# A change to a kernel

A Trainium2 kernel in raw Bass. Each change is traced through the code before it is run; then its result is given, and at the end why.

## The inputs

From the reference program:

~~~python
kernel_name = 'mk_gnn_preln_d4_gnn_r16_3c1c4b'
~~~

The reference program's inputs, by name, type and shape:

~~~text
x: float32 [3125, 128]
src: int32 [100000]
dst: int32 [100000]
edge_type_16: int32 [100000]
edge_weight: float32 [100000]
L0_gnn_W1: float32 [128, 128]
L0_gnn_a_src1: float32 [4, 32]
L0_gnn_a_dst1: float32 [4, 32]
L0_gnn_b1: float32 [128]
L0_gnn_W2: float32 [128, 128]
L0_gnn_a_src2: float32 [4, 32]
L0_gnn_a_dst2: float32 [4, 32]
L0_gnn_b2: float32 [128]
L1_gnn_weights: float32 [4, 128, 128]
L2_gnn_Wself1: float32 [128, 128]
L2_gnn_Wneigh1: float32 [128, 128]
L2_gnn_b1: float32 [128]
L2_gnn_Wself2: float32 [128, 128]
L2_gnn_Wneigh2: float32 [128, 128]
L2_gnn_b2: float32 [128]
L2_gnn_Wself3: float32 [128, 128]
L2_gnn_Wneigh3: float32 [128, 128]
L2_gnn_b3: float32 [128]
L2_gnn_Wskip1: float32 [128, 128]
L2_gnn_Wskip2: float32 [128, 128]
L2_gnn_g1: float32 [128]
L2_gnn_beta1: float32 [128]
L2_gnn_g2: float32 [128]
L2_gnn_beta2: float32 [128]
L2_gnn_g3: float32 [128]
L2_gnn_beta3: float32 [128]
L2_gnn_a1: float32 []
L2_gnn_a2: float32 []
L2_gnn_a3: float32 []
L3_gnn_edge_emb_W: float32 [16, 32]
L3_gnn_msg_W: float32 [128, 160]
L3_gnn_msg_b: float32 [128]
L3_gnn_upd_W: float32 [128, 128]
L3_gnn_upd_b: float32 [128]
L3_gnn_ln_g: float32 [128]
L3_gnn_ln_b: float32 [128]
~~~

## The kernel

This version passes the check below. Parts that the changes do not touch are left out, as marked.

~~~python
from contextlib import ExitStack
import concourse.bass as bass
from concourse import mybir
F32 = mybir.dt.float32
BF16 = mybir.dt.bfloat16
I32 = mybir.dt.int32
ALU = mybir.AluOpType
ACT = mybir.ActivationFunctionType
AX = mybir.AxisListType
N = 3125
D = 128
E = 100000
HEADS = 4
HC = D // HEADS
TYPES = 16
TYPE_ROWS = 96
TYPE_BITS = 8
TYPE_STEP = 256
TP = 128
NT = 25
CH = 7
CW = 448
NP = CH * CW
AQ = 4
AW = NP // AQ
AH = AW // 2
# ... lines 27 to 35 left out
ROUNDS = 120
GA, GB2, GH = 4, 8, 4
# ... lines 38 to 40 left out
PAIR = GA + GB2
RING = 3
# ... lines 43 to 86 left out
def turns(eng, first, last, per, body, order=None, ordered=0, after=None):
# ... lines 88 to 102 left out
def halves(eng, body):
    for t in (0, slice(1, NT - 1), NT - 1):
# ... lines 105 to 111 left out
def group(i, g):
    return slice(g * i, g * i + g) if isinstance(i, int) else bass.ds(i * g, g)
class EdgeSteps:
    def __init__(self, g, areas, dt, upto, ones, loaded, rows, eq_done, summed, targets, copied, added, border_added, carried):
        self.g, self.upto, self.ones = g, upto, ones
        self.loaded, self.rows, self.eq_done, self.summed = loaded, rows, eq_done, summed
# ... lines 118 to 134 left out
def graph_layers(nc, x, src, dst, etype, eweight, W1, as1, ad1, b1, W2, as2, ad2, b2, LW,
                 Wself1, Wneigh1, sb1, Wself2, Wneigh2, sb2, Wself3, Wneigh3, sb3, Wskip1, Wskip2,
                 g1, beta1, g2, beta2, g3, beta3, a1, a2, a3, embW, msgW, msgb, updW, updb, lng, lnb,
                 out):
    with ExitStack() as ctx:
# ... lines 140 to 142 left out
        def S(name):
            if name not in sems:
                sems[name] = ctx.enter_context(nc.semaphore(name))
            return sems[name]
# ... lines 147 to 153 left out
        table_d = nc.dram_tensor("message_table", [NP, D], F32).ap()
        turned_d = nc.dram_tensor("types_and_sources", [TURNED, TP], BF16).ap()
        part_d = nc.dram_tensor("paired_edges", [TP * RW2, 2], I32).ap()
        rows_d = nc.dram_tensor("logit_rows", [2 * HEADS, NT * TP], F32).ap()
        parts_d = nc.dram_tensor("logit_row_parts", [3, 2 * NT * TP], BF16).ap()
        rec_d = nc.dram_tensor("sorted_edges", [TP * NCH, 2], I32).ap()
        fm = sb("feature_major", [128, 9 * NP])
        def arr(k):
            return fm[:, k * NP:(k + 1) * NP]
        X, Dinv, H, Sf, Df, P0, P1, P2, P3 = (arr(k) for k in range(9))
# ... lines 164 to 169 left out
        NM = sb("node_major", [TP, NT, D])
        edges = sb("edges", [TP, 3, EC], I32)
# ... lines 172 to 182 left out
        def col(name):
            if name not in col_at:
                col_at[name] = len(col_at)
                assert len(col_at) <= 64
            return cols[:, col_at[name]:col_at[name] + 1]
        s8 = sb("s8", [TP, NT * HEADS])
        s2 = sb("s2", [TP, NT * HEADS])
        s1 = sb("s1", [TP, NT * HEADS])
        d1 = sb("d1", [TP, HEADS * NT])
        logit = [sb(f"logit_columns{k}", [TP, HEADS * NT]) for k in range(2)]
        loops = sb("loop_counts", [TS, 2, NT])
        selectors = sb("attention_columns", [128, 2 * HEADS])
# ... lines 195 to 200 stand in the diff
        hp = [tiles[:, 3 * NP + s * 256:3 * NP + (s + 1) * 256].rearrange("p (g n) -> p g n", g=2) for s in range(3)]
        den = sb("attention_sum", [128, AW])
        def accs(q):
            a = P2[:, 2 * AW:4 * AW] if q < 2 else fm[:, 3 * NP:3 * NP + 2 * AW]
            return a.rearrange("p (g n) -> p g n", g=2)
        rows = fm[0:TP, 3 * NP:7 * NP].rearrange("p (s k h n) -> p s k h n", s=2, k=2, h=HEADS)
        parts = [rows[:, s, 1, 0, :].bitcast(BF16).rearrange("p (h n) -> p h n", h=2) for s in range(2)]
# ... lines 208 to 233 left out
        idx = sb("target", [TP, 2, GB], I32)
        same = sb("same_key", [TP, 2, GB])
        wrec = sb("copies_then_records", [TP, 2 * NCH])
        rec = wrec[:, :].bitcast(I32).rearrange("p (c k) -> p c k", k=2)
# ... lines 238 to 241 left out
        place_slot = sb("place_slot", [TP, 2, GB], I32)
        rec_slot = sb("record_slot", [TP, 2, GB, 2], I32)
        totals, prefix, chunks, starts = (sb(f"bucket_{n}", [TP, NT]) for n in ("totals", "prefix", "chunks", "starts"))
        chunks_i = sb("bucket_chunks_i", [TP, NT], I32)
        tile_at = sb("tile_of_chunk", [1, NCH], I32)
        lane_row = sb("lane_row", [TP, TP])
# ... lines 248 to 267 left out
        pair_chunks_i = s2[0:COPIES, 0:NT].bitcast(I32)
# ... lines 269 to 271 left out
        part = P1[:, 0:2 * NB].bitcast(I32).rearrange("p (c k) -> p c k", k=2)
        lane = edge_words[:, 0:PAIR * ROUNDS].bitcast(F32).rearrange("p (i j) -> p i j", j=PAIR)
        offset_at = P0[0:1, 0:(ROUNDS + 1) * OFFSETS].bitcast(I32)
# ... lines 275 to 277 left out
        ring_words = PAIR * TP + GB2 * TP + PAIR * TP // 2
        def ring(s, first, n):
            return tiles[0:TP, s * ring_words + first:s * ring_words + first + n]
        hot = [ring(s, 0, PAIR * TP).rearrange("p (b n) -> p b n", n=TP) for s in range(RING)]
        src_hot = [ring(s, PAIR * TP, GB2 * TP).rearrange("p (b n) -> p b n", n=TP) for s in range(RING)]
        type_hot = [ring(s, (PAIR + GB2) * TP, PAIR * TP // 2)[0:TYPE_ROWS].bitcast(BF16).rearrange("p (b n) -> p b n", n=TP)
                    for s in range(RING)]
        msg = [Sf[:, s * GA * TP:(s + 1) * GA * TP].rearrange("p (b n) -> p b n", n=TP) for s in range(GATHERED)]
        pair_rows = [P2[:, s * GB2 * TP:(s + 1) * GB2 * TP].bitcast(BF16).rearrange("p (k n) -> p k n", k=2) for s in range(RING)]
        type_rows = [P3[0:TYPE_ROWS, s * GA * TP // 2:(s + 1) * GA * TP // 2].bitcast(BF16) for s in range(RING)]
        bent = [P3[:, (RING * GA // 2 + s * GH) * TP:(RING * GA // 2 + (s + 1) * GH) * TP].rearrange("p (b n) -> p b n", n=TP)
                for s in range(2)]
        type_sums = [H[:, s * GA * TP:(s + 1) * GA * TP] for s in range(RING)]
        type_rest, type_id = den[0:TYPE_ROWS, 512:640], den[0:TYPE_ROWS, 704:705]
        type_stack = den[0:TYPE_ROWS, 640:704].bitcast(BF16)
# ... lines 293 to 304 left out
        PS = ctx.enter_context(nc.psum_tensor("PS", [128, CH + 1, 512], F32))
        BIG, SM = PS[:, 0:CH, :], PS[:, CH, :]
        big = BIG[:, :, 0:CW]
# ... lines 308 to 317 left out
        kinks = [PS[:, 4 + 2 * h:6 + 2 * h, 0:AH] for h in range(2)]
# ... lines 319 to 324 left out
        def chunk(a, b):
            return a[:, b * CW:(b + 1) * CW]
# ... lines 327 to 340 left out
        asel, adel = mat("asel"), mat("adel")
        weT = sb("weT", [32, D])
        type_part = sb("type_part", [TYPE_ROWS, D])
# ... lines 344 to 356 left out
        def _(sp):
# ... lines 358 to 366 left out
            sp.dma_start(rec_d.rearrange("(p c) k -> p (c k)", p=TP), Dinv[:, 0:2 * NCH].bitcast(I32)).then_inc(S("records_cleared"), 16)
            sp.dma_start(part_d.rearrange("(p c) k -> p (c k)", p=TP), Dinv[:, 0:2 * RW2].bitcast(I32)).then_inc(S("records_cleared"), 16)
# ... lines 369 to 478 left out
            def load_types(i):
                sp.dma_start(type_rows[i % RING], turned_d[i * GA:(i + 1) * GA, :].rearrange("c p -> (c p)").unsqueeze(0)
                             .to_broadcast([TYPE_ROWS, GA * TP])).then_inc(S(f"types_in{i % RING}"), 16)
                sp.dma_start(pair_rows[i % RING], turned_d[NA:NA + 2 * NB, :].rearrange("(k c) p -> k c p", k=2)[:, i * GB2:(i + 1) * GB2, :].rearrange("k c p -> k (c p)").unsqueeze(0)
                             .to_broadcast([TP, 2, GB2 * TP])).then_inc(S(f"types_in{i % RING}"), 16)
# ... lines 484 to 492 left out
            for i in range(RING, ROUNDS):
                sp.wait_ge(S("hots_made"), i - RING + 1)
# ... lines 495 to 503 left out
        def _(pool):
# ... lines 505 to 574 left out
            nc.gpsimd.dma_start(wrec[:, :].bitcast(I32), rec_d.rearrange("(p c) k -> p (c k)", p=TP)).then_inc(S("records_loaded"), 16)
# ... lines 576 to 593 left out
            for i in range(ROUNDS):
                if i >= GATHERED:
                    pool.wait_ge(S("scattered"), i - GATHERED + 2)
                    pool.nop(nofuse=True)
                for a in range(GA):
                    nc.gpsimd.indirect_dma_start(
                        out=msg[i % GATHERED][:, a, :], out_offset=None, in_=table_d,
                        in_offset=bass.IndirectOffsetOnAxis(ap=rec[:, i * GA + a, 0:1], axis=0)).then_inc(S(f"gathered{i % GATHERED}"), 16)
        @block.tensor
        def _(pe):
            pe.nop().then_inc(S("tile_free"), 3)
            pe.nop().then_inc(S("hp_free"), 3)
            def mm(out_ap, lhsT, rhs, start=True, stop=True):
                return nc.tensor.matmul(out_ap, lhsT, rhs, start=start, stop=stop)
# ... lines 608 to 636 left out
            def key_rows(i, s, e, before=None):
# ... lines 638 to 643 left out
                last.then_inc(S(e.rows), 1)
# ... lines 645 to 684 left out
            def chunk_rows():
                pe.wait_ge(S("spare_inputs_made"), 2)
                mm(SM[0:COPIES, 400:401], row_upto, row_total).then_inc(S("spare_results_made"), 1)
                before_group("spare_results_read", 2, 1, 4)
            RANK_TILES = [t for t in range(12, NT) if t % 4 < 2]
            def rank_round(t, b):
# ... lines 691 to 696 left out
                mm(SM[:, 0:MC], picked[:, i, 0:1].to_broadcast([COPIES, TP]), base_parts, False, True).then_inc(S("spare_results_made"), 1)
# ... lines 698 to 730 left out
            def degree(t, u):
# ... lines 732 to 734 left out
                for b in half_banks[u]:
                    w = min(512, NP - b * 512)
                    last = mm(BIG[:, b, 0:w], ones_m[0:n, :], copy_out[u][0:n, b * 512 - HALF[u].start:b * 512 - HALF[u].start + w],
# ... lines 738 to 753 left out
            for layer in range(2):
                W = mat("W1") if layer == 0 else mat("W2")
                if layer == 0:
                    layer_norm(0)
                    pe.wait_ge(S("bucket_totals"), 1)
                    mm(SM[:, 448:448 + NT], upto[:, :], totals[:, :])
                    mm(SM[:, 480:480 + NT], ones_m, totals[:, :]).then_inc(S("bucket_sums"), 1)
# ... lines 761 to 767 left out
                for t in range(NT):
                    n = rows_of(t)
                    last = mm(SM[0:n, 2 * HEADS * t:2 * HEADS * (t + 1)], H[:, t * TP:t * TP + n], selectors[:, :])
# ... lines 771 to 792 left out
                for t in range(NT):
# ... lines 794 to 796 left out
                    for h in range(HEADS):
                        last = nc.tensor.transpose(BIG[0:n, t % CH, h * TP:(h + 1) * TP],
# ... lines 799 to 804 left out
                def add_row(m, t, h):
                    n = rows_of(t)
                    pe.wait_ge(S("kink_made"), t * 2 + (2 * NT * m + h + 1))
                    for u in range(2):
                        last = nc.tensor.matmul(kinks[h][0:n, u, :], ones_b[:, 0:n], parts[m % 2][:, h, u * AH:(u + 1) * AH],
                                                start=False, stop=True, skip_group_check=True)
                    last.then_inc(S("row_added"), 1)
                def attend(m, t, c, k, g):
# ... lines 813 to 819 left out
                    for u in range(2):
                        for e in range(2):
                            last = mm(acc[g][u][64 * e:64 * e + 64], hp[c % 3][0:n, g, 64 * e:64 * e + 64],
                                      U[c % 3][0:n, 2 * g + e, u * AH:(u + 1) * AH], first, stop)
                    if g:
                        last.then_inc(S("hp_free"), 1)
                    elif stop:
                        last.then_inc(S("pair_summed"), 1)
# ... lines 828 to 834 stand in the diff
                for h in range(2):
                    add_row(first_m, 0, h)
                for q in range(AQ):
                    m = first_m + q
                    def body(t, c, k):
                        last = isinstance(t, int) and t == NT - 1
# ... lines 841 to 850 left out
            def turn_parameters():
                for k in range(3):
                    mm(SM[:, 400 + k:401 + k], mean_m, col(f"sb{k + 1}"))
# ... lines 854 to 858 left out
            pe.wait_ge(S("w_copied"), 1)
            for k in range(3):
                aggregate(k)
            for b in range(CH):
                pe.wait_ge(S("krylov_last"), b + 1)
                for k in range(3):
                    mm(big[:, b, :], mat(f"LW{k}"), chunk(V[k], b), k == 0, False)
            pe.wait_ge(S("last_scaled"), 1)
            for b in range(CH):
                mm(big[:, b, :], mat("LW3"), chunk(P1, b), False, True).then_inc(S("lanczos_out"), 1)
            def type_products():
                pe.wait_ge(S("group_copied"), NG * 3)
                mm(SM[0:TYPE_ROWS, 0:D], embT, weT[:, :], True, False)
                mm(SM[0:TYPE_ROWS, 0:D], ones_m[0:1, 0:TYPE_ROWS], msgb_row[:, :], False, True).then_inc(S("types_made"), 1)
            layer_norm(2, type_products)
            pe.wait_ge(S("types_copied"), 1)
            for j in range(3):
                aggregate(3 + j)
                def variance(b):
                    pe.wait_ge(S("sage_square"), CH * j + b + 1)
                    mm(big[:, b, :], mean_m, chunk(P3, b)).then_inc(S("sage_var"), 1)
                for b in range(CH):
                    pe.wait_ge(S("sage_agg"), CH * j + b + 1)
                    mm(big[:, b, :], mat(f"Wself{j + 1}"), chunk(SIN[j], b), True, False)
                    mm(big[:, b, :], mat(f"Wneigh{j + 1}"), chunk(P0, b), False, True).then_inc(S("sage_out"), 1)
# ... lines 884 to 887 left out
                if j < 2:
                    for b in range(CH):
                        pe.wait_ge(S("sage_log"), CH * j + b + 1)
                        last = mm(big[:, b, :], mat(f"Wskip{j + 1}"), chunk(H, b), True, j == 0)
                        if j:
                            last = mm(big[:, b, :], ident, chunk(Sf, b), False, True)
                        last.then_inc(S("skip"), 1)
            layer_norm(6)
            pe.wait_ge(S("h3_ready"), 1)
            for t in range(NT):
                n = rows_of(t)
                last = mm(bigT[0:n, t, :], H[:, t * TP:t * TP + n], asel)
                if t % 4 == 3 or t == NT - 1:
                    last.then_inc(S("msg_x"), 1)
# ... lines 902 to 908 stand in the diff
            def scatter(messages, u, first, at):
                for c, to in enumerate(at):
                    last = nc.tensor.matmul(flat[:, bass.ds(to, TP)], messages[:, c, :], hot[u][:, first + c, :],
                                            start=False, stop=False, skip_group_check=True)
                return last
            def offsets(i, third):
# ... lines 915 to 919 left out
            def fill(u, half, at):
                for c in range(GH):
                    out_ap = SM[:, c * TP:(c + 1) * TP]
                    type_term(out_ap, u, GA + half * GH + c, False)
                    last = nc.tensor.matmul(out_ap, src_hot[u][:, half * GH + c, :], NMf[:, bass.ds(at[c], D)],
                                            start=False, stop=True, skip_group_check=True)
                last.then_inc(S("blocks_filled"), 1)
            def message_round(i, u, g, first):
                before, g_before = (u + RING - 1) % RING, (g + GATHERED - 1) % GATHERED
                at = offsets(i, 0)
                pe.wait_ge(S("hots_made"), i + 1)
                if not first:
                    pe.wait_ge(S("blocks_bent"), i * 3)
                for c in range(GA):
                    last = type_term(SM[:, c * TP:(c + 1) * TP], u, c, True)
                last.then_inc(S("blocks_filled"), 1)
                if not first:
                    scatter(bent[1], before, GA + GH, at[0:4])
# ... lines 938 to 945 left out
                scatter(bent[0], u, GA, offsets(i, 2)).then_inc(S("scattered"), 1)
            for u in range(GATHERED):
                message_round(u, u % RING, u, u == 0)
            with pe.Fori(1, ROUNDS // GATHERED) as i:
                for u in range(GATHERED):
                    message_round(i * GATHERED + u, u % RING, u, False)
            at, more = offsets(ROUNDS, 0), offsets(ROUNDS, 1)
            pe.wait_ge(S("blocks_bent"), 3 * ROUNDS)
            scatter(bent[1], RING - 1, GA + GH, at[0:4])
            pe.wait_ge(S("messages_made"), ROUNDS)
            scatter(msg[GATHERED - 1], RING - 1, 0, more[0:4]).then_inc(S("scattered"), 1)
            product([(adel, P0)], [("update_centred", 1)], "upd_out", ("agg_scaled", 0))
            product([(mean_m, LN[7][3])], [], "ln_var", ("ln_square", CH * LN_AT[7]))
            for g in range(NG):
                pe.wait_ge(S("x_final"), (min(4 * TP * (g + 1), NP) - 1) // CW + 1)
                for t in tiles_of(g):
                    n = rows_of(t)
                    last = nc.tensor.transpose(bigT[0:n, t, :], X[:, t * TP:t * TP + n], ident)
                last.then_inc(S("out_turned"), 1)
        @block.scalar
        def _(act):
# ... lines 967 to 978 left out
            def layer_norm(k, between=None):
                at = CH * LN_AT[k]
                for b in range(CH):
                    act.wait_ge(S("ln_cen"), at + b + 1)
                    A_(chunk(LN[k][3], b), chunk(LN[k][1], b), ACT.Square).then_inc(S("ln_square"), 1)
                if between:
                    between()
                for b in range(CH):
                    act.wait_ge(S("ln_var"), at + b + 1)
                    o.add(A_(chunk(LN[k][2], b), big[:, b, :], ACT.Ln, bias=col("eps5")))
                o.done()
                for b in range(CH):
                    A_(chunk(LN[k][2], b), chunk(LN[k][2], b), ACT.Exp, scale=-0.5).then_inc(S("ln_scale"), 1)
# ... lines 992 to 994 left out
            def copy_group(k, g):
# ... lines 996 to 999 left out
                A_(NM[0:n, tiles_of(g).start:tiles_of(g).stop, :],
                   SM[0:n, 0:TP * len(tiles_of(g))].rearrange("p (t n) -> p t n", n=D), ACT.Copy).then_inc(S("group_copied"), 1)
# ... lines 1002 to 1022 left out
            act.dma_start(msge[:, :], msgW[:, D:D + 32]).then_inc(S("params"), 16)
            act.dma_start(msgb_row[:, :], msgb.rearrange("(o p) -> o p", o=1)).then_inc(S("params"), 16)
            act.dma_start(emb[:, :], embW).then_inc(S("params"), 16)
            for layer in range(2):
                for b in range(CH):
                    act.wait_ge(S("gat_h"), CH * layer + b + 1)
                    A_(chunk(H, b), big[:, b, :], ACT.Copy).then_inc(S("gat_h_copied"), 1)
# ... lines 1030 to 1088 left out
                def exp_e(m, t, c, h):
                    n = rows_of(t)
                    act.wait_ge(S("row_added"), t * 2 + (2 * NT * m + h + 1))
                    A_(two(U[c % 3][0:n, h, :]), kinks[h][0:n], ACT.Exp, bias=by_source(s2, t, h)).then_inc(S("exp_e"), 1)
# ... lines 1093 to 1096 left out
                def copy_sums(q):
# ... lines 1098 to 1101 left out
                    A_(two(accs(q)[:, 1, :]), PS[:, 2:4, 0:AH], ACT.Copy).then_inc(S("sums_copied1"), 1)
# ... lines 1103 to 1130 left out
                for q in range(CH):
                    A_(chunk(P3, q), chunk(P3, q), ACT.Exp, scale=-1.0).then_inc(S("att_inverse"), 1)
# ... lines 1133 to 1136 left out
            def copy_parameters():
# ... lines 1138 to 1146 left out
                act.nop().then_inc(S("w_copied"), 1)
            layer_norm(1, copy_parameters)
            for k in range(4):
# ... lines 1150 to 1152 left out
                A_(col("t1"), col("t0"), ACT.Sqrt).then_inc(S("norm2_root"), 1)
# ... lines 1154 to 1156 left out
            def copy_types():
                act.wait_ge(S("types_made"), 1)
                A_(type_part[:, :], SM[0:TYPE_ROWS, 0:D], ACT.Copy).then_inc(S("types_copied"), 1)
            layer_norm(2, copy_types)
            for j in range(3):
                for g in range(NG):
                    copy_group(3 + j, g)
                def centre(b):
                    act.wait_ge(S("sage_out"), CH * j + b + 1)
                    A_(chunk(P2, b), big[:, b, :], ACT.Identity, bias=col(f"csb{j + 1}")).then_inc(S("sage_cen"), 1)
                def square(b):
                    act.wait_ge(S("sage_cen"), CH * j + b + 1)
                    A_(chunk(P3, b), chunk(P2, b), ACT.Square).then_inc(S("sage_square"), 1)
                def log(b):
                    act.wait_ge(S("sage_var"), CH * j + b + 1)
                    A_(chunk(P3, b), big[:, b, :], ACT.Ln, bias=col("eps5")).then_inc(S("sage_log"), 1)
                def scale(b):
                    A_(chunk(P3, b), chunk(P3, b), ACT.Exp, scale=-0.5).then_inc(S("sage_scale"), 1)
                def negative(b):
                    act.wait_ge(S("sage_z"), CH * j + b + 1)
                    A_(chunk(P3, b), chunk(P2, b), ACT.Relu, bias=col(f"nbeta{j + 1}"), scale=-1.0).then_inc(S("sage_neg"), 1)
# ... lines 1178 to 1198 left out
            def copy_type_sums(i):
                act.wait_ge(S("blocks_filled"), 3 * i + 1)
                A_(type_sums[i % RING], SM[:, 0:GA * TP], ACT.Copy).then_inc(S("blocks_bent"), 1)
# ... lines 1202 to 1220 left out
        def _(dve):
# ... lines 1222 to 1224 left out
            def signal(name):
                dve.nop().then_inc(S(name), 1)
# ... lines 1227 to 1232 left out
            def layer_norm(k, relu_to=None, between=None):
                src_arr, cen, dev, _ = LN[k]
                at = CH * LN_AT[k]
                for b in range(CH):
                    dve.wait_ge(S("ln_mean"), at + b + 1)
                    v.tensor_tensor(chunk(cen, b), chunk(src_arr, b), big[:, b, :], ALU.subtract).then_inc(S("ln_cen"), 1)
# ... lines 1239 to 1256 left out
            def add_to_x(a):
                for b in range(CH):
                    v.tensor_tensor(chunk(X, b), chunk(X, b), chunk(a, b), ALU.add).then_inc(S("ln_in"), 1)
# ... lines 1260 to 1264 left out
            def edge_steps(e):
                def equal(i, s, reused):
                    dve.wait_ge(S(e.rows), i + 1)
                    if reused:
                        dve.wait_ge(S(e.summed), i - 1)
                    v.tensor_scalar(e.border_eq[s], turned_keys[s], border_key[:, 1 - s:2 - s], None,
                                    ALU.is_equal, ALU.add, accum_out=border_ahead[:, s:s + 1]).then_inc(S(e.eq_done), 1)
                    v.tensor_copy(border_key[:, s:s + 1], ks[:, s, e.g - 1:e.g]).then_inc(S(e.eq_done), 1)
                    for b in range(e.g):
                        v.tensor_scalar(e.columns(s, b, b, e.g).rearrange("p (a n) -> p a n", n=TP),
                                        turned_keys[s][:, b:e.g, :], ks[:, s, b:b + 1], None,
                                        ALU.is_equal, ALU.add, accum_out=same[:, s, b:b + 1]).then_inc(S(e.eq_done), 1)
# ... lines 1277 to 1313 left out
            def count_buckets():
                o(v.tensor_scalar(mark_i, dstI, 7, None, ALU.logical_shift_right))
                o(v.tensor_scalar(bucket, mark_i, 1.0, None, ALU.add))
                for b in range(NT):
                    o(v.tensor_scalar(mark, bucket, float(b + 1), None, ALU.is_equal, ALU.add, accum_out=totals[:, b:b + 1]))
                signal("bucket_totals")
                one = ones_m[:, 0:1].to_broadcast([TP, TP])
                o(v.tensor_tensor_scan(lane_row[:, :], one, one, 0.0, ALU.mult, ALU.add))
                dve.wait_ge(S("bucket_sums"), 1)
                o(v.tensor_tensor(prefix[:, :], SM[:, 448:448 + NT], totals[:, :], ALU.subtract))
# ... lines 1324 to 1327 left out
                o(v.tensor_tensor(starts[:, :], starts[:, :], chunks[:, :], ALU.subtract))
# ... lines 1329 to 1338 left out
                signal("tiles_made")
            def rank_bucket(turn):
                which = bass.ds(turn, 1)
                o(v.tensor_scalar(mark, bucket, lane_row[:, which], None, ALU.is_equal))
# ... lines 1343 to 1345 left out
            def place_edges():
                o(v.tensor_copy(dstI, place))
                o(v.tensor_scalar(mark_i, dstI, 7, None, ALU.logical_shift_right))
                o(v.tensor_scalar(dstI, dstI, TP - 1, None, ALU.bitwise_and))
                o(v.scalar_tensor_tensor(dstI, dstI, float(NCH), mark_i, ALU.mult, ALU.add))
                signal("places_made")
# ... lines 1352 to 1357 left out
            o(v.tensor_copy(junk_f[:, :], junk_i[:, :]))
            junk_steps(GB, junkD, keyF)
            for k in range(3):
                o(v.tensor_copy(w3[:, :, k], wF))
                if k < 2:
                    o(v.tensor_tensor(wF, wF, w3[:, :, k], ALU.subtract))
# ... lines 1364 to 1366 left out
            signal("keys_made")
            dve.wait_ge(S("first_params"), 16 * n_first)
            for layer in range(2):
                for k, name in enumerate(("as", "ad")):
                    o(v.tensor_scalar(selectors[:, k * HEADS:(k + 1) * HEADS], block_m[:, 0:D:HC], col(f"{name}{layer + 1}"), None, ALU.mult))
                signal("terms_made")
                dve.wait_ge(S("columns_summed"), layer + 1)
                sums = SM[:, 0:2 * HEADS * NT].rearrange("p (t k) -> p t k", k=2 * HEADS)
                for n, t in ((TP, slice(0, NT - 1)), (TL, slice(NT - 1, NT))):
# ... lines 1376 to 1379 left out
                signal("terms_made")
# ... lines 1381 to 1391 left out
                def body(t, u):
                    dve.wait_ge(S("mask_made"), t * 2 + (2 * NT * layer + u + 1))
                    n = rows_of(t)
                    for h in range(HEADS):
                        part = seg[0:n, h, HALF[u]]
                        if isinstance(t, int) and t == 0:
                            v.tensor_scalar(part, mask[u], s1[:, h:h + 1], None, ALU.subtract).then_inc(S("seg_step"), 1)
# ... lines 1399 to 1402 left out
                        v.scalar_tensor_tensor(part, mask[u][0:n, :], sc, part, ALU.subtract, ALU.min).then_inc(S("seg_step"), 1)
                halves(dve, body)
                if layer == 0:
                    dve.wait_ge(S("deg_used"), 2 * NT)
                    o(v.tensor_scalar(Dinv, flat[:, 0:NP], 1.0, None, ALU.max))
                    signal("deg_read")
# ... lines 1409 to 1414 stand in the diff
                    v.tensor_reduce(smax[0:n, t, :], BIG[0:n, t % CH, 0:HEADS * TP].rearrange("p (h n) -> p h n", h=HEADS),
                                    AX.X, ALU.min).then_inc(S("smax_made"), 1)
                dve.wait_ge(S("smax_made"), NT * (layer + 1))
                low = logit[1][:, :]
                o(v.scalar_tensor_tensor(by_head(low), smax[:, :, :].rearrange("p t h -> p h t"), -1.0, s_by_head, ALU.mult, ALU.max))
                o(v.tensor_tensor(low, low, d1[:, :], ALU.add))
# ... lines 1421 to 1428 stand in the diff
                for k in range(3):
                    o(v.tensor_copy(row_parts[:, k, :], whole))
# ... lines 1431 to 1436 stand in the diff
                    dve.wait_ge(S("placed"), 16 * 2 * HEADS * (AQ * layer + q + 1))
                    v.tensor_scalar(p3, p3, 1e-16, None, ALU.max).then_inc(S("sums_bounded"), 1)
                def copy_sums(q):
                    m = AQ * layer + q
                    dve.wait_ge(S("pair_summed"), m + 1)
                    if m:
                        dve.wait_ge(S("placed"), 16 * 2 * HEADS * m)
                    v.tensor_copy(two(accs(q)[:, 0, :]), PS[:, 0:2, 0:AH]).then_inc(S("sums_copied0"), 1)
                def logits(q, t, c):
                    base, n = NT * (AQ * layer + q), rows_of(t)
                    dve.wait_ge(S("hp_free"), t + (base + 1))
                    for h in range(2, HEADS):
                        i = t * HEADS + h
                        sc = s8[0:n, i:i + 1] if isinstance(t, int) else s8[:, bass.ds(i, 1)]
                        v.scalar_tensor_tensor(U[c % 3][0:n, h, :], rows[0:n, q % 2, 0, h, :], sc, rows[0:n, q % 2, 1, h, :],
# ... lines 1452 to 1479 left out
                for q in range(CH):
                    dve.wait_ge(S("att_inverse"), CH * layer + q + 1)
                    v.tensor_tensor(chunk(P1, q), chunk(P2, q), chunk(P3, q), ALU.mult).then_inc(S("att_scaled"), 1)
# ... lines 1483 to 1487 left out
            square_sum(H, H, "t0")
            o(v.tensor_scalar(col("t0"), col("t0"), 1e-12, None, ALU.max))
            signal("norm2")
            dve.wait_ge(S("norm2_root"), 1)
            o(v.reciprocal(col("t2"), col("t1")))
            for j in range(1, 4):
                for name in ("Wself", "Wneigh"):
                    o(v.tensor_reduce(col("t0"), mat(f"{name}{j}"), AX.X, ALU.add))
                    o(v.tensor_scalar(col("t0"), col("t0"), -1.0 / D, None, ALU.mult))
                    o(v.tensor_scalar(mat(f"{name}{j}"), mat(f"{name}{j}"), col("t0"), None, ALU.add))
# ... lines 1498 to 1500 left out
            def column_tiles():
# ... lines 1502 to 1508 left out
                o(v.tensor_scalar(col("lane_id").bitcast(I32), junk_i[:, 0:1], TP - 1, None, ALU.bitwise_and))
                o(v.tensor_copy(col("lane_id"), col("lane_id").bitcast(I32)))
                o(v.tensor_scalar(col("junk_id"), col("lane_id"), float((NB - NA) * TP), None, ALU.add))
# ... lines 1512 to 1516 left out
            def mark_sources():
# ... lines 1518 to 1522 left out
                for i in range(NT):
                    o.add(v.tensor_scalar(marks[i], code, float(i + 1), None, ALU.is_equal))
                o.done()
                signal("spare_inputs_made")
# ... lines 1527 to 1533 left out
            def pair_bases():
# ... lines 1535 to 1561 left out
                for r in (slice(32, 64), slice(64, 96)):
                    o(v.tensor_copy(base_parts[r, :], rest[r, :]))
                o(v.tensor_tensor(rest[64:96, :], rest[64:96, :], base_parts[64:96, :], ALU.subtract))
                o(v.tensor_copy(base_parts[64:96, :], rest[64:96, :]))
                signal("spare_inputs_made")
            def place_pairs():
                for i in range(NT):
                    dve.wait_ge(S("spare_results_made"), i + 3)
                    v.scalar_tensor_tensor(ranked, code, float(i + 1), SM[:, 0:MC], ALU.is_equal, ALU.mult).then_inc(S("spare_results_read"), 1)
# ... lines 1571 to 1574 left out
                o(v.tensor_scalar(place2_i, place2_i, TP - 1, None, ALU.bitwise_and))
                o(v.scalar_tensor_tensor(place2_i, place2_i, float(RW2), spare_i, ALU.mult, ALU.add))
                signal("places_made")
# ... lines 1578 to 1582 left out
            for j in range(3):
                for b in range(CH):
                    bank_summed(dve, j, b)
                    o.add(v.tensor_tensor_reduce(chunk(P2, b), big[:, b, :], chunk(V[j], b), 1.0, 0.0, ALU.mult, ALU.add, alphas[:, b:b + 1]))
                o.done()
                o(v.tensor_reduce(col("alpha"), alphas[:, :], AX.X, ALU.add))
                o(v.tensor_scalar(col("alpha"), col("alpha"), -1.0, col("t2"), ALU.mult, ALU.mult))
                def along(b):
                    if j:
                        ins = v.scalar_tensor_tensor(chunk(P2, b), chunk(V[j], b), col("alpha"), chunk(P3, b), ALU.mult, ALU.add)
                    else:
                        ins = v.tensor_scalar(chunk(P2, b), chunk(V[j], b), col("alpha"), None, ALU.mult)
# ... lines 1595 to 1597 left out
                for b in range(CH):
# ... lines 1599 to 1601 left out
                    v.scalar_tensor_tensor(chunk(P1, b), big[:, b, :], col("t2"), chunk(P2, b), ALU.mult, ALU.add).then_inc(S(done), 1)
                dve.wait_ge(S(done), at + CH)
                square_sum(P1, P1, "t0")
                signal("norm2")
# ... lines 1606 to 1615 left out
                else:
                    o(v.tensor_scalar(mat("LW3"), mat("LW3"), col("t2"), None, ALU.mult))
                    signal("last_scaled")
            for b in range(CH):
                dve.wait_ge(S("lanczos_out"), b + 1)
                v.scalar_tensor_tensor(chunk(X, b), big[:, b, :], 0.0, chunk(X, b), ALU.max, ALU.add).then_inc(S("ln_in"), 1)
            layer_norm(2, H)
            dve.wait_ge(S("degree_inverse"), 1)
            def split_records():
                dve.wait_ge(S("records_loaded"), 32)
                def stage(r):
# ... lines 1627 to 1631 left out
                    for at, n, records, ops in ((0, NA, rec[:, 0:NA, 1], (TYPE_BITS, TYPES - 1, ALU.logical_shift_right, ALU.bitwise_and)),
                                                (NA, NB, part[:, :, 1], (TYPE_BITS, TYPES - 1, ALU.logical_shift_right, ALU.bitwise_and)),
                                                (NA + NB, NB, part[:, :, 0], (TP - 1, None, ALU.bitwise_and))):
                        a, b = max(first, at), min(stop, at + n)
                        if a < b:
                            o(v.tensor_scalar(to[:, a - first:b - first].bitcast(I32), records[:, a - at:b - at], *ops))
                    o(v.tensor_copy(to, to.bitcast(I32)))
                    signal("spare_inputs_made")
                def read_turned(r):
# ... lines 1641 to 1643 left out
                    signal("spare_results_read")
                stage(0)
                stage(1)
                for ahead, records, n in ((0, rec[:, 0:NA, 1], GA), (GA, part[:, :, 1], GB2)):
                    to = lane[:, :, ahead:ahead + n]
                    o(v.tensor_scalar(to.bitcast(I32), records.rearrange("p (i j) -> p i j", j=n), TYPE_STEP - 1, None, ALU.bitwise_and))
                    o(v.tensor_copy(to, to.bitcast(I32)))
                for r in range(STAGES):
# ... lines 1652 to 1663 stand in the diff
                                           ALU.mult, ALU.mult).then_inc(S("sage_z"), 1)
                def bent(b):
                    dve.wait_ge(S("sage_neg"), CH * j + b + 1)
                    v.scalar_tensor_tensor(chunk(P0 if j else Sf, b), chunk(P3, b), col(f"slope{j + 1}"), chunk(P2, b),
                                           ALU.mult, ALU.add).then_inc(S("sage_bent"), 1)
                def result(b):
# ... lines 1670 to 1672 left out
                    if j == 0:
                        v.scalar_tensor_tensor(chunk(Df, b), chunk(Sf, b), col("beta1"), big[:, b, :],
                                               ALU.add, ALU.add).then_inc(S("part_ready"), 1)
                    elif j == 1:
                        v.scalar_tensor_tensor(chunk(Sf, b), chunk(P0, b), col("beta12"), big[:, b, :],
                                               ALU.add, ALU.add).then_inc(S("part_ready"), 1)
                    else:
                        v.scalar_tensor_tensor(chunk(X, b), chunk(P0, b), col("beta3"), chunk(X, b),
# ... lines 1681 to 1684 left out
                        scaled(b + 1)
                    bent(b)
                    if b:
                        result(b - 1)
                result(CH - 1)
            layer_norm(6, H)
# ... lines 1691 to 1711 stand in the diff
            sources, targets = (part[0:1, :, k].rearrange("p (i j) -> p i j", j=GB2) for k in range(2))
            for half, first in ((0, 4), (1, 12)):
                o(v.tensor_scalar(at[:, 0:ROUNDS, first:first + GH], sources[:, :, half * GH:(half + 1) * GH], TP * 31, None, ALU.bitwise_and))
            for half, first, later in ((0, 16, 0), (1, 0, 1)):
                o(v.tensor_scalar(at[:, later:ROUNDS + later, first:first + GH], targets[:, :, half * GH:(half + 1) * GH], 5, TP * 31,
# ... lines 1717 to 1749 stand in the diff
            for b in range(CH):
                at = slice(b * 512, min(b * 512 + 512, N))
                v.tensor_tensor(P0[:, at], flat[:, at], Dinv[:, at], ALU.mult).then_inc(S("agg_scaled"), 1)
            for b in range(CH):
                dve.wait_ge(S("upd_out"), b + 1)
                v.tensor_tensor(chunk(P2, b), big[:, b, :], chunk(Df, b), ALU.add).then_inc(S("ln_cen"), 1)
            def stretched(b):
                dve.wait_ge(S("ln_scale"), CH * LN_AT[7] + b + 1)
                v.scalar_tensor_tensor(chunk(P2, b), chunk(P2, b), col("lng"), chunk(P3, b),
                                       ALU.mult, ALU.mult).then_inc(S("out_scaled"), 1)
            stretched(0)
            for b in range(CH):
# ... lines 1762 to 1764 left out
                v.tensor_tensor(chunk(X, b), chunk(X, b), chunk(P2, b), ALU.add).then_inc(S("x_final"), 1)
# ... lines 1766 to 1772 left out
def kernel(**inputs):
# ... lines 1774 to 1785 left out
    args.append(nc.dram_tensor("out_0_dram", (N, D), _mybir.dt.float32, kind="ExternalOutput").ap())
# ... lines 1787 to 1789 left out
~~~

## The check

Each version is built for the chip and then run in the instruction-level simulator with its race detector on. The run must end, and the outputs must be finite and agree with the reference within bounds. A version can fail by a data race, a semaphore race, a deadlock, NaN or inf, wrong values, a read of memory that it has not written, or a refusal by the build. The simulator fills memory that was never written with NaN and refuses most reads of bytes that still belong to an earlier tile. The race detector takes semaphore waits and drains, with what follows from them, as order. Queue order serves between TensorE's matmuls and transposes, except in the row-tile case below; on another engine it does not order a compute instruction's write after an earlier compute instruction's read, whatever the distance. It also counts as data races, when nothing orders them, two engines on one PSUM bank and 32-partition quadrant, reads included; two matmuls from different row tiles of one tiling mode into one bank and quadrant; and two Pool instructions in which different Q7 cores both read or both write the same 16 partitions, the cores being counted from each operand's start partition. A wait on an engine's compute instruction covers its earlier compute instructions. Most reads of SBUF or PSUM bytes last written under another tensor's name are refused, padding included.

## Change 1, to the kernel above

~~~diff
--- before.py
+++ after.py
@@ -195,6 +195,7 @@
         smax = sb("smax", [TP, NT, HEADS])
         ident, mean_m, ones_m, block_m = mat("ident"), mat("mean"), mat("ones"), mat("block")
         zeros = sb("zeros", [TP, 512])[:, :]
+        zeros_b = zeros.bitcast(BF16)
         junk_i = sb("junk_i", [TP, GB], I32)
         junk_f = sb("junk_f", [TP, GB])
         U = [tiles[:, s * NP:(s + 1) * NP].rearrange("p (h n) -> p h n", h=HEADS) for s in range(3)]
@@ -828,7 +829,7 @@
                 pe.wait_ge(S("rows_turned"), layer + 1)
                 for h in range(2):
                     for u in range(2):
-                        last = mm(kinks[h][:, u, :], zeros[:, 0:TP], zeros[:, 0:AH])
+                        last = mm(kinks[h][:, u, :], zeros_b[:, 0:TP], zeros_b[:, 0:AH])
                 last.then_inc(S("primed"), 1)
                 pe.wait_ge(S("rows_in0"), 16 * 3 * (2 * layer + 1))
                 first_m = AQ * layer
@@ -902,7 +903,7 @@
             product([(mean_m, Df)], [("msg_x_copied", CH), ("update_source", 1)], "source_mean")
             for b in range(CH):
                 pe.wait_ge(S("source_centred"), b + 1)
-                nc.tensor.matmul(BIG[:, b, :], zeros[:, 0:D], zeros, start=True, stop=False, skip_group_check=True)
+                nc.tensor.matmul(BIG[:, b, :], zeros_b[:, 0:D], zeros_b[:, 0:512], start=True, stop=False, skip_group_check=True)
             pe.wait_ge(S("tiles_made"), 2)
             def type_term(out_ap, u, c, stop):
                 return nc.tensor.matmul(out_ap, type_hot[u][:, c, :], type_stack[:, :], start=True, stop=stop, skip_group_check=True)
@@ -1409,6 +1410,7 @@
                     dve.wait_ge(S("loops_moved"), 16)
                     o(v.tensor_scalar(loops[:, 1, :], loops[:, 0, :], 1.0, None, ALU.add))
                     signal("loops_made")
+                o(v.memset(rows[:, 0, 1, 0, :], 0.0))
                 for t in range(NT):
                     dve.wait_ge(S("seg_turned"), NT * layer + t + 1)
                     n = rows_of(t)
@@ -1421,8 +1423,6 @@
                 o(v.scalar_tensor_tensor(low, low, 0.2, low, ALU.mult, ALU.max))
                 o(v.tensor_tensor(logit[0][:, 2 * NT:], d1[:, 2 * NT:], low[:, 2 * NT:], ALU.subtract))
                 o(v.scalar_tensor_tensor(low, d1[:, :], 0.2, low, ALU.mult, ALU.subtract))
-                for s in range(2):
-                    o(v.memset(rows[:, s, 1, 0, :], 0.0))
                 signal("columns_made")
                 dve.wait_ge(S("rows_turned"), layer + 1)
                 whole = turned_rows[0:2 * NT, 1, :]
@@ -1431,6 +1431,7 @@
                     if k < 2:
                         o(v.tensor_tensor(row_rest, whole, row_parts[:, k, :], ALU.subtract))
                         whole = row_rest
+                o(v.memset(rows[:, 1, 1, 0, :], 0.0))
                 signal("row_split")
                 def bound(q):
                     p3 = wide(P3, q)
@@ -1652,12 +1653,42 @@
                     read_turned(r)
                     if r + 2 < STAGES:
                         stage(r + 2)
+            def lane_hots(i):
+                u = i % RING
+                if i >= RING:
+                    dve.wait_ge(S("scattered"), i - RING + 2)
+                for b in range(PAIR):
+                    v.tensor_scalar(hot[u][:, b, :], lane_row[:, :], lane[:, i, b:b + 1], None, ALU.is_equal)
+            def row_hots(i):
+                u = i % RING
+                dve.wait_ge(S(f"types_in{u}"), 32 * (i // RING + 1))
+                v.tensor_scalar(type_hot[u][:, 0:GA, :].rearrange("p b n -> p (b n)"), type_rows[u], type_id, None, ALU.is_equal)
+                v.tensor_scalar(type_hot[u][:, GA:PAIR, :].rearrange("p b n -> p (b n)"), pair_rows[u][0:TYPE_ROWS, 0, :], type_id, None, ALU.is_equal)
+                v.tensor_scalar(src_hot[u].rearrange("p b n -> p (b n)"), pair_rows[u][:, 1, :], col("lane_id"), None,
+                                ALU.is_equal).then_inc(S("hots_made"), 1)
             for j in range(3):
                 if j == 2:
                     split_records()
                 for b in range(CH):
                     bank_summed(dve, 3 + j, b)
                     v.tensor_tensor(chunk(P0, b), big[:, b, :], chunk(Dinv, b), ALU.mult).then_inc(S("sage_agg"), 1)
+                if j == 2:
+                    dve.wait_ge(S("w_copied"), 1)
+                    o(v.tensor_reduce(col("t0"), adel, AX.X, ALU.add))
+                    o(v.tensor_scalar(col("t0"), col("t0"), -1.0 / D, None, ALU.mult))
+                    o(v.tensor_scalar(adel, adel, col("t0"), None, ALU.add))
+                    signal("update_centred")
+                    o(v.tensor_scalar(type_id[:, :].bitcast(I32), junk_i[0:TYPE_ROWS, 0:1], 31, None, ALU.bitwise_and))
+                    o(v.tensor_copy(type_id[:, :], type_id[:, :].bitcast(I32)))
+                    dve.wait_ge(S("types_copied"), 1)
+                    o(v.tensor_copy(type_stack[:, :], type_part[:, :]))
+                    o(v.tensor_tensor(type_rest[:, :], type_part[:, :], type_stack[:, :], ALU.subtract))
+                    for r in (slice(32, 64), slice(64, 96)):
+                        o(v.tensor_copy(type_stack[r, :], type_rest[r, :]))
+                    o(v.tensor_tensor(type_rest[64:96, :], type_rest[64:96, :], type_stack[64:96, :], ALU.subtract))
+                    o(v.tensor_copy(type_stack[64:96, :], type_rest[64:96, :]))
+                    lane_hots(0)
+                    lane_hots(1)
                 def scaled(b):
                     dve.wait_ge(S("sage_scale"), CH * j + b + 1)
                     v.scalar_tensor_tensor(chunk(P2, b), chunk(P2, b), col(f"g{j + 1}"), chunk(P3, b),
@@ -1691,21 +1722,6 @@
             signal("h3_ready")
             o(v.tensor_scalar(Df, H, col("updb"), None, ALU.add))
             signal("update_source")
-            dve.wait_ge(S("w_copied"), 1)
-            o(v.tensor_reduce(col("t0"), adel, AX.X, ALU.add))
-            o(v.tensor_scalar(col("t0"), col("t0"), -1.0 / D, None, ALU.mult))
-            o(v.tensor_scalar(adel, adel, col("t0"), None, ALU.add))
-            signal("update_centred")
-            o(v.tensor_scalar(X, X, col("lnb"), None, ALU.add))
-            o(v.tensor_scalar(type_id[:, :].bitcast(I32), junk_i[0:TYPE_ROWS, 0:1], 31, None, ALU.bitwise_and))
-            o(v.tensor_copy(type_id[:, :], type_id[:, :].bitcast(I32)))
-            dve.wait_ge(S("types_copied"), 1)
-            o(v.tensor_copy(type_stack[:, :], type_part[:, :]))
-            o(v.tensor_tensor(type_rest[:, :], type_part[:, :], type_stack[:, :], ALU.subtract))
-            for r in (slice(32, 64), slice(64, 96)):
-                o(v.tensor_copy(type_stack[r, :], type_rest[r, :]))
-            o(v.tensor_tensor(type_rest[64:96, :], type_rest[64:96, :], type_stack[64:96, :], ALU.subtract))
-            o(v.tensor_copy(type_stack[64:96, :], type_rest[64:96, :]))
             at = offset_at.rearrange("p (i j) -> p i j", j=OFFSETS)
             o(v.memset(offset_at[:, 0:OFFSETS].bitcast(F32), 0.0))
             o(v.memset(offset_at[:, ROUNDS * OFFSETS:].bitcast(F32), 0.0))
@@ -1717,33 +1733,24 @@
                                   ALU.logical_shift_right, ALU.bitwise_and))
             o(v.tensor_copy(at[:, 1:ROUNDS + 1, 8:8 + GA], tile_at[:, 0:NA].rearrange("p (i j) -> p i j", j=GA)))
             signal("tiles_made")
-            for b in range(CH):
-                dve.wait_ge(S("source_mean"), b + 1)
-                v.tensor_tensor(chunk(Df, b), chunk(Df, b), big[:, b, :], ALU.subtract).then_inc(S("source_centred"), 1)
-            dve.wait_ge(S("source_centred"), CH)
-            def make_hots(i):
-                u = i % RING
-                if i >= RING:
-                    dve.wait_ge(S("scattered"), i - RING + 2)
-                for b in range(PAIR):
-                    v.tensor_scalar(hot[u][:, b, :], lane_row[:, :], lane[:, i, b:b + 1], None, ALU.is_equal)
-                dve.wait_ge(S(f"types_in{u}"), 32 * (i // RING + 1))
-                v.tensor_scalar(type_hot[u][:, 0:GA, :].rearrange("p b n -> p (b n)"), type_rows[u], type_id, None, ALU.is_equal)
-                v.tensor_scalar(type_hot[u][:, GA:PAIR, :].rearrange("p b n -> p (b n)"), pair_rows[u][0:TYPE_ROWS, 0, :], type_id, None, ALU.is_equal)
-                v.tensor_scalar(src_hot[u].rearrange("p b n -> p (b n)"), pair_rows[u][:, 1, :], col("lane_id"), None,
-                                ALU.is_equal).then_inc(S("hots_made"), 1)
             def add_types(i):
                 u = i % RING
                 dve.wait_ge(S("blocks_bent"), 3 * i + 1)
                 dve.wait_ge(S(f"gathered{i % GATHERED}"), 16 * GA * (i // GATHERED + 1))
                 rows_ = msg[i % GATHERED].rearrange("p b n -> p (b n)")
                 v.tensor_tensor(rows_, rows_, type_sums[u], ALU.add).then_inc(S("types_added"), 1)
-            make_hots(0)
-            make_hots(1)
+            row_hots(0)
+            row_hots(1)
+            for b in range(CH):
+                dve.wait_ge(S("source_mean"), b + 1)
+                v.tensor_tensor(chunk(Df, b), chunk(Df, b), big[:, b, :], ALU.subtract).then_inc(S("source_centred"), 1)
+            dve.wait_ge(S("source_centred"), CH)
             for i in range(ROUNDS):
                 add_types(i)
                 if i + 2 < ROUNDS:
-                    make_hots(i + 2)
+                    lane_hots(i + 2)
+                    row_hots(i + 2)
+            o(v.tensor_scalar(X, X, col("lnb"), None, ALU.add))
             dve.wait_ge(S("table_out"), 16 * CH)
             o(v.memset(P0[:, N:NP], 0.0))
             dve.wait_ge(S("scattered"), ROUNDS + 1)
~~~

### Trace

1. Hunks in order.
 a. `zeros_b = zeros.bitcast(BF16)`: a bf16 view [128, 1024] of the 512-word `zeros`.
 b. The four `kinks` priming matmuls take `zeros_b[:, 0:TP]` and `zeros_b[:, 0:AH]`; PSUM banks 4 to 7.
 c. The `BIG` zeroing matmuls take `zeros_b[:, 0:D]` and `zeros_b[:, 0:512]`; banks 0 to 6.
 d. `memset(rows[:, 0, 1, 0, :])` moves ahead of the `smax` loop.
 e. The pair of memsets before `columns_made` goes.
 f. `memset(rows[:, 1, 1, 0, :])` comes after the row splitting, before `row_split`.
 g. `make_hots` is split into `lane_hots` and `row_hots`; at j == 2 the `adel` centring, `type_id`, `type_stack`, `lane_hots(0)` and `lane_hots(1)` run after the `sage_agg` loop.
 h. The old block after `update_source` goes; `X + lnb` leaves with it.
 i. `row_hots(0)` and `row_hots(1)` now precede the `source_centred` loop; rounds call both halves; `X + lnb` follows the rounds.

2. bf16 zeros (a to c). AW = 3136/4 = 784 and AH = 392, so the moving widths are 392 and 512, inside the 1024 bf16 columns and one PSUM bank. Both operands are bf16 and the output stays fp32. The bytes are the leading words of `zeros`, which the passing version already read at 0:512 under the same name; zero words are zero bf16 pairs. `start` defaults to True in `mm` and is written in the other call, so bits are cleared and set on the same columns as before. Bank 4 to 7 and bank 0 to 6 hold the same zero result. Closed.

3. Where do the memsets land? `rows` is `fm[0:TP, 3 * NP:7 * NP]`, with n = 4*3136/16 = 784. Slot s=0, k=1, h=0 starts at 4*784 = 3136, so fm words 4*NP to 4*NP+784: the first quarter of `Df`. Slot s=1 starts at 12*784 = 9408, so fm words 6*NP to 6*NP+784: the first quarter of `P1`.

4. Does the early memset of `Df` hit data that the transposes into `BIG[0:n, t % CH, ...]` still read? The definition of `seg` is left out, as are those of `mask` and `copy_out`. A `seg` of four heads by about 3125 fp32 columns needs some 12500 words, and `tiles` is not large enough: its highest printed extent is 3*NP + 768 = 10176. So fm is a likely home. Four arrays starting at `P0` would leave `Df` free and would contain `P1`, but no printed line fixes this. In layer 1 no printed wait stands between `halves(dve, body)` and the memset, so a `mask` in `Df` would also be exposed. Printed lines show no overlap; this remains open as a risk.

5. Layer 1 against layer 0's use of the same slot: `parts[0]` was read by PE's `add_row` matmuls. Those precede the kinks that ACT exponentiates, the sums copied by `copy_sums`, and `att_scaled`, on which the second layer's H depends. Seg steps of layer 1 come after these through `columns_summed`, which DVE awaits with `layer + 1`. That chain covers the earlier reads.

6. Late memset of s=1. Its readers are PE through `parts[1]`, after a DMA fills some rows. The split parts come from `row_parts`, and `signal("row_split")` follows the memset. `o(...)` was used directly before the same signal for the last split copy, so the memset takes the same position. Could it wipe `row_parts` or `turned_rows`? In the passing version those buffers were written after that memset, and `parts[1]` had to keep its zeros outside the rows that the DMA fills for the `ones_b[:, 0:n]` matmul; an overlap would have spoilt that already. Whether the SP's fill of parts waits on `row_split` is in left-out lines, but the data for it exist only after the split. For s=0, the memset now precedes `columns_made`, as before. Closed on the printed data flow.

7. `lane_hots(0)` and `lane_hots(1)` at j == 2. They write `hot[0]` at tiles words 0 to 1535 and `hot[1]` at 3328 to 4863. Those words are shared with `U` and probably with the tiles feeding `aggregate(5)`. All seven `bank_summed(dve, 5, b)` precede the writes. The TensorE page of the Trainium skill says matmuls start and complete in program order, so the last bank's sum covers earlier matmul reads, and the loads those matmuls consumed. No later aggregate exists: `aggregate(3 + j)` ends at 5. What follows on PE uses `mat(...)`, `chunk`, `H`. Closed. Reads: `lane` is written in `split_records()` with `o`, before; `lane_row` by the scan in `count_buckets`. `lane_hots(2)` at i+2 = 2 needs no `scattered` wait since slot 2 is fresh; `lane_hots(3)` waits `scattered` >= 2, the same value as before. At i = 119, `lane_hots(119)` waits for 118.

8. Does `hots_made` still cover the lane part? `row_hots` increments on its last instruction, and a wait on it covers earlier DVE instructions, the earlier `lane_hots` included. `row_hots(i)` for i >= 3 writes `type_hot` and `src_hot` only after `lane_hots(i)` has waited on `scattered`. Both stay guarded.

9. Moved type preparation. `type_rest`, `type_stack`, `type_id` lie in `den` words 512 to 704. `den` served attention, which is finished. Use of `den` by staging in `split_records` is not printed, yet all its reading is on this queue or acknowledged before. `type_part` is guarded by `types_copied`, which ACT raises during `layer_norm(2, copy_types)`, ahead of its j loop; PE's wait for it also precedes `aggregate(3)`. `adel` is guarded by `w_copied`; its printed PE user waits `update_centred`. `col("t0")` has no reader in the sage steps printed. No cycle, since both awaited signals are old by then.

10. `update_centred` now rises long before `h3_ready`. Would another waiter use it as proof that P2 or P3 is free? The printed waiter is `product([(adel, P0)], [("update_centred", 1)], ...)`, which also waits `agg_scaled`. SP lines 484 to 492 are left out.

11. `row_hots(0)` before `source_centred`: can a cycle form? DVE waits `types_in0` >= 32, from `load_types(0)` on SP. PE waits `source_centred`, which DVE raises afterwards. A cycle needs SP to wait on `source_centred` or something beyond it before the first loads. Only the later loads are printed: `sp.wait_ge(S("hots_made"), i - RING + 1)`, and load 3 needs 1, met by `row_hots(0)`. The `msg_x` chain runs off `h3_ready`, already signalled, so a wait on `msg_x_copied` or `table_out` would be met. No printed cycle. Load 3 overwrites `type_rows[0]` and `pair_rows[0]` after the compares that read them; the `source_centred` loop touches `Df` and PSUM only.

12. `X + lnb` after the rounds. Rounds use Sf, H, P2, P3, tiles and `den`; none writes X. The LN 6 readers of X finished before `h3_ready`. The `o` precedes the final `chunk(X, b)` add, so the sum is the same up to nothing reordered within X. Closed.

13. Weighing. No fault follows from printed lines. The riskiest new access is `hot[0]` written into `tiles` at j == 2, closed by `bank_summed(dve, 3 + j, b)` over all seven banks. What remains are the unseen placement of `mask` against the early `Df` memset, which would be a race, and the unseen SP waits, which would give a hang or a race. The forecast is that the version passes.

Verdict before the run: it passes the check (chance of passing: 73 in 100).

### Result

The version passed the check. It also gave the right result on a Trainium2 chip.

## Why change 1 passed

A near version failed with a data race:

~~~text
RaceCondition: Single-core race (core 0)
WRITE(feature_major) without proper synchronization with prior op WRITE(feature_major) which is DVE instruction #2158, but this WRITE is only synchronized with DVE instructions through #2157. The current op is SDMA packets on HWDGE queue of SP (qSPDynamicHW) engines 0,1,2 (#168 on engine 0).
Prior Instruction I-20230 : DVE Memset out=[dt.float32@feature_major_set+18816:[[28224, 128], [1, 784]]] mode=Const constant=0  update:S[dve_order]++1
[cut]
~~~

From that version to this one:

~~~diff
--- before.py
+++ after.py
@@ -1432,6 +1432,6 @@
                         o(v.tensor_tensor(row_rest, whole, row_parts[:, k, :], ALU.subtract))
                         whole = row_rest
+                o(v.memset(rows[:, 1, 1, 0, :], 0.0))
                 signal("row_split")
-                o(v.memset(rows[:, 1, 1, 0, :], 0.0))
                 def bound(q):
                     p3 = wide(P3, q)
~~~

The place most easily broken is the memset that moved past the row splitting. `rows[:, 1, 1, 0, :]` starts at 3·3136 + 3·3136 = 18816 words of `feature_major` and runs for 784. The near version's message names exactly this range: a DVE Memset at `feature_major_set+18816`, `[1, 784]`, followed by an unordered write from SP's DMA queue `qSPDynamicHW`. That is likely the fill of `parts[1]`, which aliases those words; the message does not print the second instruction's destination, and SP's lines are left out.

The two versions differ only in the order of two lines. In the near one, `signal("row_split")` came before the memset, so a wait on that signal reached DVE instruction #2157 and not the memset, #2158. Here the memset stands before `signal("row_split")`, and the signal covers it. The rule comes from the check, which takes semaphore waits, with what follows from them, as order: `o(...)` makes DVE wait for the memset before the nop of `signal("row_split")`, and a wait on that signal covers nothing that DVE issues later. The message shows the last part applied.

The s=0 memset likewise stays ahead of `columns_made` and `row_split`. The early `hot` writes come after every `bank_summed(dve, 3 + j, b)` of j == 2, so the last aggregate's matmuls have finished.

The trace in hindsight. The forecast was right. Step 6 decided it, placing the memset before `row_split`, but rested on a guess: "the data for it exist only after the split"; SP's waits are left out, and the near version's message now supports the link.

Step 3 holds on recount: "the first quarter of `Df`" and "the first quarter of `P1`". The base of `rows` is 3·NP, so s=0 lies at 3·3136 + 3136 = 12544 = 4·NP, which is `Df`, and s=1 at 9408 + 9408 = 18816 = 6·NP, which is `P1`: the arrays are right, and 784 of 3136 is a quarter.

The pass settles, for the simulator, step 4's doubt over `mask` and `seg` and step 11's over SP's waits.

To carry over. When a memset of a buffer that a DMA later fills is moved along its engine's queue, check that it still precedes the increment the DMA's issuer waits on and, where a nop carries that increment, that the engine has waited for the memset before it (here through `o`); a memset one line after that increment is unordered with the DMA unless something else, such as a later wait, orders the two.
